# A change to a kernel

A Trainium2 kernel in raw Bass. Each change is traced through the code before it is run; then its result is given, and at the end why.

## The inputs

From the reference program:

~~~python
kernel_name = 'mk_seq_preln_d1_jaxref_r8_c0f7f3'
~~~

The reference program's inputs, by name, type and shape:

~~~text
L0_attn_x: float32 [4, 512, 128]
L0_attn_W_rvk: float32 [384, 128]
L0_attn_W_out: float32 [128, 128]
L0_attn_time_decay: float32 [128]
L0_attn_time_first: float32 [128]
L0_ffn_Wqkv: float32 [6, 128, 3072]
L0_ffn_q_scale: float32 [6, 64]
L0_ffn_k_scale: float32 [6, 64]
L0_ffn_Wo: float32 [6, 1024, 128]
L0_ffn_ln_g: float32 [6, 128]
L0_ffn_ln_b: float32 [6, 128]
L0_ffn_W1: float32 [6, 128, 682]
L0_ffn_b1: float32 [6, 682]
L0_ffn_W2: float32 [6, 341, 128]
L0_ffn_b2: float32 [6, 128]
~~~

## The kernel

This version passes the check below. Parts that the changes do not touch are left out, as marked.

~~~python
from contextlib import ExitStack
import numpy as np
import concourse.bass as bass
from concourse import mybir
F32 = mybir.dt.float32
F32R = mybir.dt.float32r
BF16 = mybir.dt.bfloat16
I32 = mybir.dt.int32
ALU = mybir.AluOpType
ACT = mybir.ActivationFunctionType
AX = mybir.AxisListType
P = 128
BATCH, SEQ = 4, 512
DEPTH, HEADS, DH, WINDOW = 6, 16, 64, 32
INNER = HEADS * DH
NBLK = SEQ // P
NWIN = P // WINDOW
ITEMS = DEPTH * BATCH
BLOCKS = ITEMS * NBLK
CHUNK = 512
HPC = CHUNK // DH
QK_CHUNKS = 2 * INNER // CHUNK
# ... lines 23 to 25 left out
DIM_INNER = int(P * 4 * 2 / 3)
HID = [P, P, DIM_INNER - 2 * P]
NHID = len(HID)
QK_SCALE = 8.0
EPS = 1e-5
# ... lines 31 to 33 left out
    ident = np.eye(P, dtype=np.float32)
    center = (np.eye(P) - 1.0 / P).astype(np.float32)
    half = np.arange(0, DH, 2, dtype=np.float32)
# ... lines 37 to 60 left out
def need(eng, sem, value, most=None):
    value = value if most is None else min(value, most)
    if value > 0:
        eng.wait_ge(sem, value)
class Chain:
    def __init__(self, eng, sem, base=0):
        self.eng, self.sem, self.count, self.base = eng, sem, 0, base
# ... lines 68 to 76 left out
        self.hi, self.lo = sb("w_hi", [P, self.SLOTS, CHUNK], F32R), sb("w_lo", [P, self.SLOTS, CHUNK], F32R)
# ... lines 78 to 100 left out
    for kind, src in ((0, q_scale), (2, k_scale)):
        rows, swap = qk_rows[:, layer % 2, kind, :], qk_rows[:, layer % 2, kind + 1, :]
        for dst, lo, hi in ((rows, 0, DH), (swap[:, 0:h], h, DH), (swap[:, h:DH], 0, h)):
            sp.dma_start(dst, src[layer:layer + 1, lo:hi].to_broadcast([P, hi - lo])).then_inc(loaded, 16)
def build(nc, x, w_rvk, w_out, time_decay, time_first, w_qkv, q_scale, k_scale, w_o, ln_g, ln_b,
          w_1, b_1, w_2, b_2, ident_in, center_in, rot_in, mask_in, out):
    x_res_dram = nc.dram_tensor("x_res_scratch", (P, BATCH, SEQ), F32, kind="Internal").ap()
    with ExitStack() as whole:
# ... lines 109 to 112 left out
        bank = [whole.enter_context(nc.psum_tensor(f"bank{i}", [P, 512], F32)) for i in range(6)]
        wide = whole.enter_context(nc.psum_tensor("wide", [P, 2, 512], F32))
        bank += [wide[:, 0, :], wide[:, 1, :]]
        ident = sb("ident", [P, P])
        center = sb("center", [P, P])
        mean_col = sb("mean_col", [P, 1])
        x_state = sb("x_state", [P, BATCH, SEQ])
        vecs = sb("vecs", [P, 2 * NHID + 3, DEPTH])
        B1_UP, B1_GATE, B2, LN_G, LN_B = 0, NHID, 2 * NHID, 2 * NHID + 1, 2 * NHID + 2
# ... lines 122 to 131 left out
def time_mixing(nc, weights, w_qkv, bank, x, w_rvk, w_out, time_decay, time_first, q_scale, k_scale,
# ... lines 133 to 136 left out
    with ExitStack() as ctx:
# ... lines 138 to 148 left out
        var, rstd, root_s, root_w = (sb(name, [P, BATCH * NBLK]) for name in ("var", "rstd", "root_s", "root_w"))
        var2, rstd2, nt2 = (sb(name, [P, 2, NBLK]) for name in ("var2", "rstd2", "nt2"))
        xn = sb("xn", [P, BATCH * NBLK, P])
# ... lines 152 to 154 left out
        xd, yd, e1, e2, f1, f2, rwkv, x_res, xc, xsq = (sb(name, [P, 2, SEQ]) for name in (
            "xd", "yd", "e1", "e2", "f1", "f2", "rwkv", "x_res", "xc", "xsq"))
# ... lines 157 to 165 left out
        xn_ready, xt_ready, xt_evac, k_ready, v_ready, r_ready, k_evac, v_evac, er_ready = (
            sem(s) for s in ("xn_ready", "xt_ready", "xt_evac", "k_ready", "v_ready", "r_ready", "k_evac", "v_evac", "er_ready"))
# ... lines 168 to 175 left out
        def real(b):
            return 0 <= b < BATCH
# ... lines 178 to 317 left out
            def residual(b):
                if not real(b):
                    return
                p = b % 2
                dve.wait_ge(o_ready, b + 1)
                dve.wait_ge(xt_evac, 2 * b + 2)
                need(dve, stored[p], 16 * (b // 2))
                need(dve, cen_ready, b - 1)
                dve.tensor_tensor(x_res[:, p], bank[5][:], x_t[:, b], ALU.add).then_inc(res_ready, 1)
# ... lines 327 to 418 left out
            def take_centred(b):
                if not real(b):
                    return
                p = b % 2
                act.wait_ge(cen_ready, b + 1)
                need(act, xl_ready, b - 1)
                act.activation(xsq[:, p], bank[6][:], ACT.Square).then_inc(cen_evac, 1)
                act.copy(xc[:, p], bank[6][:]).then_inc(cen_evac, 1)
# ... lines 427 to 454 left out
        def _(pe):
# ... lines 456 to 478 left out
            def centre(b):
                if not real(b):
                    return
                p = b % 2
                pe.wait_ge(res_ready, b + 1)
                need(pe, xl_ready, b)
                pe.matmul(bank[6][:], center[:], x_res[:, p], start=True, stop=True).then_inc(cen_ready, 1)
                pe.wait_ge(cen_evac, 2 * b + 1)
                need(pe, seeded, b)
                for j in range(NBLK):
                    mm = pe.matmul(bank[7][:, j:j + 1], xsq[:, p, j * P:(j + 1) * P], mean_col[:], start=True, stop=True)
                mm.then_inc(st_ready, 1)
# ... lines 491 to 522 left out
            pe.wait_ge(loaded_v, 16 * (3 + 2 * NHID))
            pe.transpose(bank[1][:, 0:N_VEC], vec_rows[:], ident[0:N_VEC, 0:N_VEC]).then_inc(v_turned, 1)
            centre(BATCH - 1)
            widen(BATCH - 1)
def transformer(nc, bank, wide, weights, w_qkv, q_scale, k_scale, w_o, w_1, w_2, ident, center, mean_col, x_state, vecs, qk_rows,
                rot, mask_bf, ident_bf, vec_at, x_res_dram, out):
# ... lines 529 to 536 stand in the diff
    SINES = 3
    with ExitStack() as ctx:
# ... lines 539 to 544 left out
        xs = sb("xs", [P, SEQ])
# ... lines 546 to 549 left out
        squares = sb("squares", [P, 2, CHUNK])
        norm2, root_t, root_w = (sb(name, [P, NORMS + NBLK]) for name in ("norm2", "root_t", "root_w"))
        rnorm = sb("rnorm", [P, 2, NORMS + NBLK])
# ... lines 553 to 561 left out
        w_o_s = sb("w_o_s", [P, 2, PAIRS, P])
        w_2_s = sb("w_2_s", [P, NHID, P])
        w_1_hi, w_1_lo = sb("w_1_hi", [P, 2 * NHID, P], F32R), sb("w_1_lo", [P, 2 * NHID, P], F32R)
        xn_hi, xn_lo = sb("xn_hi", [P, SEQ], F32R), sb("xn_lo", [P, SEQ], F32R)
        x1, xs2, hidden = sb("x1", [P, 2, SEQ]), sb("xs2", [P, SEQ]), sb("hidden", [P, NHID, SEQ])
        xc = xn = sb("xc_xn", [P, SEQ])
        xsq = gated = sb("xsq_gated", [P, SEQ])
        x_res, o_nat = weights.raw[:, 0, :], weights.raw[:, 1, :].rearrange("p (j c) -> p j c", c=P)
        x_res_loaded, x1_full, out_turned, out_taken = sem("x_res_loaded"), sem("x1_full"), sem("out_turned"), sem("out_taken")
        out_stored = sem("out_stored")
        w_o_loaded, w_1_loaded, w_2_loaded = sem("w_o_loaded"), sem("w_1_loaded"), sem("w_2_loaded")
        w_1_rounded, w_1_split, rows_loaded, xn_copied = sem("w_1_rounded"), sem("w_1_split"), sem("rows_loaded"), sem("xn_copied")
        v_moved = sems("v_moved", NBLK)
        projected, qk_turned, scored, p_turned = sems("projected", 6), sems("qk_turned", 4), sem("scored"), sems("p_turned", 2)
        weighed, o_turned, wo_done = sems("weighed", 2), sems("o_turned", 2), sem("wo_done")
        centred, var_done, rstd_wide = sem("centred"), sem("var_done"), sem("rstd_wide")
        gate_ready, up_ready, y_ready = sem("gate_ready"), sem("up_ready"), sem("y_ready")
        rotated, summed, rooted = sems("rotated", 4), sems("summed", 4), sem("rooted")
        maxed, shifted, inverted, o_normed = sems("maxed", 2), sems("shifted", 2), sems("inverted", 2), sems("o_normed", 2)
        x1_done, var_taken, xn_scaled = sem("x1_done"), sem("var_taken"), sem("xn_scaled")
        hidden_ready, x2_done = sem("hidden_ready"), sem("x2_done")
        dve_seq, constants_ready = sem("dve_seq"), sem("constants_ready")
        v_taken, squared, qk_taken = sems("v_taken", 2), sems("squared", 4), sems("qk_taken", 4)
        exp_done, p_taken, o_taken = sems("exp_done", 2), sems("p_taken", 2), sems("o_taken", 2)
        xs_copied, xs2_ready, cen_taken = sem("xs_copied"), sem("xs2_ready"), sem("cen_taken")
        xn_ready, gelu_done = sem("xn_ready"), sem("gelu_done")
        added, normed, xs_ready = sems("added", 4), sems("normed", 4), sem("xs_ready")
        raw_used, tables_ready = weights.raw_used, weights.tables_ready
        def live(g):
            return 0 <= g < BLOCKS
        def real(item):
# ... lines 593 to 604 stand in the diff
        @block.sync
        def _(sp):
# ... lines 607 to 625 left out
            def load_x_res(m):
# ... lines 627 to 630 left out
                sp.wait_ge(w_1_split, 4 * DEPTH)
                sp.dma_start(x_res, x_res_dram[:, b, :]).then_inc(x_res_loaded, 16)
            def store(m):
                if not last(m):
                    return
# ... lines 636 to 644 stand in the diff
                    if t == NBLK - 2:
# ... lines 646 to 662 left out
                if t == 2:
                    load_x_res(item - 1)
# ... lines 665 to 671 stand in the diff
                if not real(item):
                    return
                cols = slice(part * SEQ // 2, (part + 1) * SEQ // 2)
                pool.wait_ge(xs_copied, 3 * (2 * item + part + 1))
                pool.tensor_tensor(xs_lo[:, cols], xs[:, cols],
                                   xs_hi[:, cols].bitcast(F32), ALU.subtract).then_inc(xs_ready, 1)
            def add(g, c):
                if not live(g):
                    return
                pool.wait_ge(rotated[c], g + 1)
                pool.tensor_tensor(qk[:, g % 2, c, :], qk[:, g % 2, c, :], qk_sin[:, (QK_CHUNKS * g + c) % SINES, :], ALU.add).then_inc(added[c], 1)
            def normalise(g, c):
                if not live(g):
                    return
                pool.wait_ge(rooted, g + 1)
                pool.wait_ge(added[c], g + 1)
                view = qk[:, g % 2, c, :].rearrange("p (h d) -> p h d", d=DH)
                pool.tensor_tensor(view, view, rnorm[:, g % 2, c * HPC:(c + 1) * HPC].unsqueeze(2)
                                   .to_broadcast([P, HPC, DH]), ALU.mult).then_inc(normed[c], 1)
            def split_xn(m):
                if not real(m):
                    return
                pool.wait_ge(xn_copied, 2 * (m + 1))
                pool.tensor_tensor(xn_lo[:], xn[:], xn_hi[:].bitcast(F32), ALU.subtract).then_inc(xn_ready, 1)
            def add_first_residual(m):
                if not last(m):
                    return
                b = m % BATCH
# ... lines 700 to 708 stand in the diff
                ending = item % BATCH == BATCH - 1 and layer + 1 < DEPTH and t == NBLK - 1
                opening = item % BATCH == 0 and 0 < layer < DEPTH and t == 0
# ... lines 711 to 755 left out
                if middle and t == 0:
                    pool.wait_ge(rows_loaded, 16 * 6 * (layer + 1))
# ... lines 758 to 763 stand in the diff
            for z in (xs[:, 0:1], k_t[:, :, 0:PAD], xs2[:, 0:1], v[0:PAD, 0, 0, :, :]):
                dve.memset(z, 0.0).then_inc(constants_ready, 1)
            for z in (w_1_hi, w_1_lo):
                for j in (NHID - 1, 2 * NHID - 1):
                    dve.tensor_scalar(z[:, j, HID[-1]:P], ident[:, HID[-1]:P], 0.0, 0.0, ALU.mult, ALU.add).then_inc(constants_ready, 1)
            dve.memset(v[:, :, 1, :, DH:DH + 1], 1.0).then_inc(constants_ready, 1)
            dve.wait_ge(constants_ready, N_CONST)
            def rotate(g, c):
# ... lines 772 to 788 left out
                dve.tensor_tensor(
# ... lines 790 to 792 left out
                    .to_broadcast([P, HPC, 2, DH // 2]), ALU.mult).then_inc(rotated[c], 1)
            def sum_squares(g, c):
# ... lines 795 to 797 left out
                dve.tensor_reduce(norm2[:, c * HPC:(c + 1) * HPC],
# ... lines 799 to 817 stand in the diff
                seq(dve.tensor_tensor(w, s, y, ALU.mult))
                seq(dve.scalar_tensor_tensor(s, w, -10.0 / 3.0, w, ALU.add, ALU.mult))
# ... lines 820 to 823 left out
            def maximum(g, r):
                if not live(g):
                    return
                dve.wait_ge(scored, 2 * (g + 1))
                dve.tensor_reduce(row_max[:, r, :], bank[4 + r][:].rearrange("p (s k) -> p s k", k=2 * WINDOW),
                                  AX.X, ALU.max).then_inc(maxed[r], 1)
            def shift(g, r):
                if not live(g):
                    return
                dve.wait_ge(maxed[r], g + 1)
                need(dve, p_turned[r], g - 1)
                dve.tensor_tensor(probs[:, g % 2, r, :].rearrange("p (s k) -> p s k", k=2 * WINDOW),
                                  bank[4 + r][:].rearrange("p (s k) -> p s k", k=2 * WINDOW),
                                  row_max[:, r, :].unsqueeze(2).to_broadcast([P, HPC, 2 * WINDOW]),
                                  ALU.subtract).then_inc(shifted[r], 1)
# ... lines 839 to 849 left out
            def residual(g):
                if not live(g):
                    return
                item, t = divmod(g, NBLK)
                cols = slice(P * t, P * (t + 1))
# ... lines 855 to 893 stand in the diff
                root(step - 1)
# ... lines 895 to 915 left out
                if t == 1:
# ... lines 917 to 922 stand in the diff
            def shift_tokens(item, part):
                if not real(item):
                    return
                xb = batch_slot(item)
                lo, hi = part * SEQ // 2, (part + 1) * SEQ // 2
                before, lo1 = 3 * (2 * item + part), max(lo, 1)
# ... lines 929 to 952 left out
            def take_qk(g, c):
                if not live(g):
                    return
                t = g % NBLK
                act.wait_ge(qk_turned[c], g + 1)
                need(act, scored, 2 * g)
                pairs = slice(4 * (c % 2), 4 * (c % 2) + 4)
                dst = q_t[:, pairs, :] if c < 2 else k_t[:, pairs, PAD + P * t:PAD + P * (t + 1)]
                act.copy(dst, bank[2 + c % 2][:].rearrange("p (h d) -> p h d", d=P)).then_inc(qk_taken[c], 1)
            def exponentiate(g, r):
                if not live(g):
                    return
                act.wait_ge(shifted[r], g + 1)
                act.activation(probs[:, g % 2, r, :], probs[:, g % 2, r, :], ACT.Exp, scale=QK_SCALE).then_inc(exp_done[r], 1)
            def take_probs(g, r):
                if not live(g):
                    return
                act.wait_ge(p_turned[r], g + 1)
                need(act, weighed[1], 2 * g)
                act.copy(p_t[:, r, :, :], bank[2 + r][:].rearrange("p (s q) -> p s q", q=P)).then_inc(p_taken[r], 1)
            def take_o(g, m):
                if not live(g):
                    return
                act.wait_ge(o_turned[m], g + 1)
                need(act, wo_done, g - 1)
# ... lines 978 to 1027 stand in the diff
                if t == 2:
                    shift_tokens(item + 1, 0)
# ... lines 1030 to 1054 left out
                if t == 0:
                    gelu(item - 2, 0)
# ... lines 1057 to 1062 stand in the diff
                if not live(g):
                    return
                item, t = divmod(g, NBLK)
                if t == 0:
                    pe.wait_ge(raw_used, W_CHUNKS * layer_of(item) + c + 1)
# ... lines 1068 to 1084 left out
            def turn_qk(g, c, before, value):
                if not live(g):
                    return
                pe.wait_ge(normed[c], g + 1)
                need(pe, before, value)
                for j in range(4):
                    mm = pe.transpose(bank[2 + c % 2][:, j * P:(j + 1) * P],
                                      qk[:, g % 2, c, j * P:(j + 1) * P], ident[:])
                mm.then_inc(qk_turned[c], 1)
            def score(g, step):
# ... lines 1095 to 1097 left out
                for c in range(QK_CHUNKS):
                    pe.wait_ge(qk_taken[c], g + 1)
# ... lines 1100 to 1115 stand in the diff
                for s in range(2):
                    for place in range(NWIN):
                        w = 2 * (place % 2) + place // 2
                        col = (NWIN * s + place) * 2 * WINDOW
                        for h in range(4):
                            pair = 4 * s + h
                            for r in range(2):
                                row = slice(DH * r, DH * (r + 1))
                                mm = pe.matmul(bank[4 + r][WINDOW * h:WINDOW * (h + 1), col:col + 2 * WINDOW],
                                               q_t[row, pair, WINDOW * w:WINDOW * (w + 1)],
                                               k_t[row, pair, tok + WINDOW * w:tok + WINDOW * w + 2 * WINDOW],
# ... lines 1127 to 1142 stand in the diff
            def weigh(g, m):
                if not live(g):
# ... lines 1145 to 1153 left out
                for s in range(2):
                    for r in range(2):
                        quad = 2 * s + r
                        for h in range(4):
                            for w in range(2):
                                row = slice(2 * WINDOW * w, 2 * WINDOW * (w + 1))
                                mm = pe.matmul(wide[WINDOW * h:WINDOW * (h + 1), w, quad * (DH + 1):(quad + 1) * (DH + 1)],
                                               p_t[row, r, 2 * s + m, WINDOW * h:WINDOW * (h + 1)],
# ... lines 1162 to 1174 stand in the diff
                                          o[:, m, w, 2 * s:2 * s + 2, :].rearrange("p r d -> p (r d)"), ident[:])
                mm.then_inc(o_turned[m], 1)
            def merge_heads(g):
# ... lines 1178 to 1181 left out
                pe.wait_ge(o_taken[0], g + 1)
                pe.wait_ge(o_taken[1], g + 1)
                need(pe, shifted[0], g + 2, BLOCKS)
                need(pe, x1_done, g)
                for p in range(PAIRS):
# ... lines 1187 to 1250 stand in the diff
                turn_qk(step - 2, 0, qk_taken[2], step - 1)
# ... lines 1252 to 1255 left out
                project(step, Q1)
# ... lines 1257 to 1273 stand in the diff
                    turn_out(item - 2)
# ... lines 1275 to 1278 left out
                weigh(step - 2, 0)
# ... lines 1280 to 1285 stand in the diff
def kernel(**inputs):
# ... lines 1287 to 1302 left out
~~~

## The check

Each version is built for the chip and then run in the instruction-level simulator with its race detector on. The run must end, and the outputs must be finite and agree with the reference within bounds. A version can fail by a data race, a semaphore race, a deadlock, NaN or inf, wrong values, a read of memory that it has not written, or a refusal by the build. The simulator fills memory that was never written with NaN and refuses most reads of bytes that still belong to an earlier tile.

## Change 1, to the kernel above

~~~diff
--- before.py
+++ after.py
@@ -529,8 +529,9 @@
     B1_UP, B1_GATE, B2, LN_G, LN_B = vec_at
     V0, Q0, Q1, K0, K1, V1 = range(6)
     QK_OF = {Q0: 0, Q1: 1, K0: 2, K1: 3}
-    TAIL_STEPS = 10
-    STEPS = BLOCKS + TAIL_STEPS
+    PART = SEQ // 2
+    OPEN = ITEMS - 2
+    TAILS = ITEMS + 1
     PAD = WINDOW
     NORMS = QK_CHUNKS * HPC
     N_CONST = 9
@@ -593,12 +594,27 @@
             return 0 <= item < ITEMS
         def layer_of(item):
             return item // BATCH
+        def tail_layer(n):
+            return min(n, ITEMS - 1) // BATCH
+        def cols_of(n):
+            return slice(0, SEQ) if n < ITEMS - 1 else slice(PART * (n - ITEMS + 1), PART * (n - ITEMS + 2))
+        def width_of(n):
+            return SEQ if n < ITEMS - 1 else PART
+        def up_bank(n):
+            return bank[4] if n < OPEN or n == TAILS - 1 else bank[0]
+        def gate_bank(n):
+            return bank[5] if n < OPEN or n == TAILS - 1 else bank[1]
+        def hid_count(n, j):
+            return NHID * n + j + 1 if n < ITEMS - 1 else NHID * (ITEMS - 1) + 2 * j + n - ITEMS + 2
         def last(item):
-            return ITEMS - BATCH <= item < ITEMS
+            return ITEMS - BATCH <= item < ITEMS - 1
+        def xsq_of(n):
+            return xsq if n < ITEMS - 1 else squares[:, 0, :]
+        def o_nat_of(n):
+            lo = PART * (n - ITEMS + 1)
+            return o_nat if n < ITEMS - 1 else squares[:, 1, lo:lo + PART].rearrange("p (j c) -> p j c", c=P)
         def batch_slot(item):
-            return x_state[:, item % BATCH, :]
-        def root_count(g):
-            return g + 1 if live(g) else BLOCKS + 1
+            return x_state[:, min(item, ITEMS - 1) % BATCH, :]
         def bank_of(c):
             return bank[c % 2]
         block = ctx.enter_context(nc.Block())
@@ -636,9 +652,14 @@
                 b = m % BATCH
                 sp.wait_ge(out_taken, b + 1)
                 sp.dma_start(out[b].rearrange("(j p) c -> p j c", p=P), o_nat).then_inc(out_stored, 16)
+            def store_part(n):
+                part = n - ITEMS + 1
+                sp.wait_ge(out_taken, BATCH + part)
+                sp.dma_start(out[BATCH - 1, PART * part:PART * (part + 1)].rearrange("(j p) c -> p j c", p=P),
+                             o_nat_of(n)).then_inc(out_stored, 16)
             load_w_o(0)
             load_w_2(0)
-            for step in range(STEPS):
+            for step in range(BLOCKS):
                 item, t = divmod(step, NBLK)
                 layer = layer_of(item + 1)
                 if (item + 1) % BATCH == 0 and layer < DEPTH and t >= NBLK - 2:
@@ -665,7 +686,13 @@
                     store(item - 2)
                 if item % BATCH == 1 and 1 <= layer_of(item) < DEPTH and t == 2:
                     load_w_2(layer_of(item))
-            sp.wait_ge(out_stored, 16 * BATCH)
+            sp.wait_ge(xs_ready, 2 * ITEMS)
+            sp.wait_ge(x1_full, BATCH - 1)
+            sp.dma_start(xs[:], x_res_dram[:, BATCH - 1, :]).then_inc(x_res_loaded, 16)
+            store(OPEN)
+            store_part(ITEMS - 1)
+            store_part(TAILS - 1)
+            sp.wait_ge(out_stored, 16 * (BATCH + 1))
         @block.gpsimd
         def _(pool):
             def split_tokens(item, part):
@@ -700,9 +727,15 @@
                 pool.wait_ge(x_res_loaded, 16 * (b + 1))
                 pool.wait_ge(xs2_ready, 2 * (m + 1))
                 pool.tensor_tensor(x1[:, m % 2, :], x1[:, m % 2, :], x_res, ALU.add).then_inc(x1_full, 1)
+            def add_first_residual_part(n):
+                cols = cols_of(n)
+                pool.wait_ge(x_res_loaded, 16 * BATCH)
+                pool.wait_ge(xs2_ready, 2 * (n + 1))
+                x1_part = x1[:, (ITEMS - 1) % 2, cols]
+                pool.tensor_tensor(x1_part, x1_part, xs[:, cols], ALU.add).then_inc(x1_full, 1)
             split_tokens(0, 0)
             split_tokens(0, 1)
-            for step in range(STEPS):
+            for step in range(BLOCKS):
                 item, t = divmod(step, NBLK)
                 layer = layer_of(item)
                 middle = item % BATCH == 2 and layer + 1 < DEPTH
@@ -758,6 +791,16 @@
                     weights.make_tables(pool, layer + 1, qk_rows, rot)
                 if middle and t in (2, 3):
                     split_weights(layer + 1, t - 2)
+            g = BLOCKS - 1
+            add(g, 2)
+            add_first_residual(OPEN)
+            normalise(g, 2)
+            normalise(g, 3)
+            normalise(g, 0)
+            normalise(g, 1)
+            split_xn(OPEN)
+            add_first_residual_part(ITEMS - 1)
+            add_first_residual_part(TAILS - 1)
         @block.vector
         def _(dve):
             seq = Chain(dve, dve_seq)
@@ -799,19 +842,23 @@
                                   squares[:, c % 2, :].rearrange("p (h d) -> p h d", d=DH),
                                   AX.X, ALU.add).then_inc(summed[c], 1)
             def root(g):
+                if not live(g):
+                    return
                 item, t = divmod(g, NBLK)
                 with_var = t == NBLK - 1 and real(item - 1)
-                if not live(g) and not with_var:
-                    return
-                cols = slice(0 if live(g) else NORMS, NORMS + NBLK if with_var else NORMS)
-                x, y = norm2[:, cols], rnorm[:, g % 2, cols]
-                s, w = root_t[:, cols], root_w[:, cols]
-                if live(g):
-                    for c in range(QK_CHUNKS):
-                        dve.wait_ge(summed[c], g + 1)
-                    need(dve, normed[1], g - 1)
+                for c in range(QK_CHUNKS):
+                    dve.wait_ge(summed[c], g + 1)
+                need(dve, normed[1], g - 1)
                 if with_var:
                     dve.wait_ge(var_taken, item)
+                inverse_root(g % 2, slice(0, NORMS + NBLK if with_var else NORMS))
+            def root_part(n):
+                lo = NORMS + PART // P * (n - ITEMS + 1)
+                dve.wait_ge(var_taken, n + 1)
+                inverse_root(n % 2, slice(lo, lo + PART // P))
+            def inverse_root(slot, cols):
+                x, y = norm2[:, cols], rnorm[:, slot, cols]
+                s, w = root_t[:, cols], root_w[:, cols]
                 seq(dve.tensor_scalar(x, x, 1e-24, None, ALU.max))
                 seq(dve.tensor_scalar(y.bitcast(I32), x.bitcast(I32), -0.5, float(0x5F3759DF), ALU.mult, ALU.add))
                 seq(dve.tensor_tensor(s, x, y, ALU.mult))
@@ -855,39 +902,51 @@
                 dve.wait_ge(wo_done, g + 1)
                 dve.tensor_tensor(x1[:, item % 2, cols], bank[4][:, 0:P], batch_slot(item)[:, cols],
                                   ALU.add).then_inc(x1_done, 1)
-            def take_var(m):
-                if not real(m):
-                    return
-                dve.wait_ge(var_done, m + 1)
-                dve.tensor_scalar(norm2[:, NORMS:], bank[4][:, 0:NBLK], EPS, None, ALU.add).then_inc(var_taken, 1)
-            def scale_xn(m):
-                if not real(m):
-                    return
-                dve.wait_ge(rstd_wide, m + 1)
-                dve.wait_ge(cen_taken, 2 * (m + 1))
-                need(dve, up_ready, NHID * m)
-                dve.scalar_tensor_tensor(xn[:], xc[:], vecs[:, LN_G, layer_of(m):layer_of(m) + 1], bank[4][:],
-                                         ALU.mult, ALU.mult).then_inc(xn_scaled, 1)
-            def gate(m, j):
-                if not real(m):
-                    return
-                n = HID[j]
-                dve.wait_ge(gelu_done, NHID * m + j + 1)
-                dve.wait_ge(up_ready, NHID * m + j + 1)
-                need(dve, y_ready, m)
-                dve.scalar_tensor_tensor(hidden[0:n, j, :], bank[4][0:n, :],
-                                         vecs[0:n, B1_UP + j, layer_of(m):layer_of(m) + 1],
-                                         gated[0:n, :], ALU.add, ALU.mult).then_inc(hidden_ready, 1)
-            def finish_item(m):
-                if not real(m):
-                    return
-                dve.wait_ge(y_ready, m + 1)
-                dve.wait_ge(x1_done, NBLK * (m + 1))
-                if last(m):
-                    dve.wait_ge(x1_full, m % BATCH + 1)
-                dve.scalar_tensor_tensor(batch_slot(m), bank[5][:], vecs[:, B2, layer_of(m):layer_of(m) + 1],
-                                         x1[:, m % 2, :], ALU.add, ALU.add).then_inc(x2_done, 1)
-            for step in range(STEPS):
+            def take_var(n):
+                if n < 0:
+                    return
+                dve.wait_ge(var_done, n + 1)
+                if n < ITEMS - 1:
+                    dst, src = norm2[:, NORMS:], bank[4][:, 0:NBLK]
+                else:
+                    lo = NORMS + PART // P * (n - ITEMS + 1)
+                    dst, src = norm2[:, lo:lo + PART // P], bank[5][:, PART:PART + PART // P]
+                dve.tensor_scalar(dst, src, EPS, None, ALU.add).then_inc(var_taken, 1)
+            def scale_xn(n):
+                if n < 0:
+                    return
+                cols = cols_of(n)
+                dve.wait_ge(rstd_wide, n + 1)
+                dve.wait_ge(cen_taken, 2 * (n + 1))
+                need(dve, up_ready, NHID * min(n, ITEMS - 1))
+                dve.scalar_tensor_tensor(xn[:, cols], xc[:, cols], vecs[:, LN_G, tail_layer(n):tail_layer(n) + 1],
+                                         up_bank(n)[:, 0:width_of(n)], ALU.mult, ALU.mult).then_inc(xn_scaled, 1)
+            def split_xn_part(n):
+                cols = cols_of(n)
+                dve.wait_ge(xn_copied, 2 * (n + 1))
+                dve.tensor_tensor(xn_lo[:, cols], xn[:, cols], xn_hi[:, cols].bitcast(F32), ALU.subtract).then_inc(xn_ready, 1)
+            def gate(n, j):
+                if n < 0:
+                    return
+                rows, cols = slice(0, HID[j]), cols_of(n)
+                dve.wait_ge(gelu_done, hid_count(n, j))
+                dve.wait_ge(up_ready, hid_count(n, j))
+                need(dve, y_ready, min(n, ITEMS - 1))
+                dve.scalar_tensor_tensor(hidden[rows, j, cols], up_bank(n)[rows, 0:width_of(n)],
+                                         vecs[rows, B1_UP + j, tail_layer(n):tail_layer(n) + 1],
+                                         gated[rows, cols], ALU.add, ALU.mult).then_inc(hidden_ready, 1)
+            def finish_item(n):
+                if n < 0:
+                    return
+                cols, slot = cols_of(n), min(n, ITEMS - 1) % 2
+                dve.wait_ge(y_ready, n + 1)
+                dve.wait_ge(x1_done, min(NBLK * (n + 1), BLOCKS))
+                if n >= ITEMS - BATCH:
+                    dve.wait_ge(x1_full, n - (ITEMS - BATCH) + 1)
+                dve.scalar_tensor_tensor(batch_slot(n)[:, cols], gate_bank(n)[:, 0:width_of(n)],
+                                         vecs[:, B2, tail_layer(n):tail_layer(n) + 1],
+                                         x1[:, slot, cols], ALU.add, ALU.add).then_inc(x2_done, 1)
+            for step in range(BLOCKS):
                 item, t = divmod(step, NBLK)
                 if t == 1:
                     gate(item - 2, 1)
@@ -917,6 +976,42 @@
                     finish_item(item - 2)
                 sum_squares(step, 3)
                 normalise(step - 2, 0)
+            g, b, c = BLOCKS - 1, ITEMS - 1, TAILS - 1
+            root(g)
+            normalise(g - 2, 1)
+            maximum(g - 1, 0)
+            maximum(g - 1, 1)
+            shift(g - 1, 0)
+            scale_xn(OPEN)
+            shift(g - 1, 1)
+            residual(g - 2)
+            maximum(g, 0)
+            shift(g, 0)
+            maximum(g, 1)
+            shift(g, 1)
+            normalise(g - 1, 0)
+            normalise(g - 1, 1)
+            gate(OPEN, 0)
+            normalise(g, 0)
+            gate(OPEN, 1)
+            residual(g - 1)
+            normalise(g, 1)
+            gate(OPEN, 2)
+            take_var(b)
+            root_part(b)
+            residual(g)
+            finish_item(OPEN)
+            take_var(c)
+            root_part(c)
+            scale_xn(b)
+            scale_xn(c)
+            split_xn_part(b)
+            split_xn_part(c)
+            for j in range(NHID):
+                gate(b, j)
+                gate(c, j)
+            finish_item(b)
+            finish_item(c)
         @block.scalar
         def _(act):
             half = P // 2
@@ -978,50 +1073,70 @@
                 dst = o_t[:, g % 2, :, :].rearrange("p a (w m q) -> p w m a q", w=2, q=WINDOW)
                 act.copy(dst[:, :, m, :, :],
                          bank[2 + m][:].rearrange("p (w a q) -> p w a q", w=2, q=WINDOW)).then_inc(o_taken[m], 1)
-            def shift_tail(m):
-                if not real(m):
-                    return
-                act.wait_ge(x1_done, NBLK * (m + 1))
-                need(act, centred, m)
-                act.copy(xs2[0:half, :], x1[0:half, m % 2, :]).then_inc(xs2_ready, 1)
-                act.copy(xs2[half:P, 1:SEQ], x1[half:P, m % 2, 0:SEQ - 1]).then_inc(xs2_ready, 1)
-            def take_centred(m):
-                if not real(m):
-                    return
-                act.wait_ge(centred, m + 1)
-                need(act, hidden_ready, NHID * m)
-                need(act, up_ready, NHID * m)
-                act.activation(xsq[:], bank[5][:], ACT.Square).then_inc(cen_taken, 1)
-                act.copy(xc[:], bank[5][:]).then_inc(cen_taken, 1)
-            def bias_xn(m):
-                if not real(m):
-                    return
-                act.wait_ge(xn_scaled, m + 1)
-                bias = vecs[:, LN_B, layer_of(m):layer_of(m) + 1]
-                act.activation(xn_hi[:], xn[:], ACT.Identity, bias=bias).then_inc(xn_copied, 1)
-                act.wait_ge(xn_copied, 2 * m + 1)
-                act.activation(xn[:], xn[:], ACT.Identity, bias=bias).then_inc(xn_copied, 1)
-            def gelu(m, j):
-                if not real(m):
-                    return
-                n = HID[j]
-                act.wait_ge(gate_ready, NHID * m + j + 1)
+            def shift_tail(n):
+                if n < 0:
+                    return
+                need(act, centred, min(n, ITEMS - 1))
+                if n < ITEMS - 1:
+                    act.wait_ge(x1_done, NBLK * (n + 1))
+                    upper, lower = slice(0, SEQ), slice(1, SEQ)
+                elif n == ITEMS - 1:
+                    act.wait_ge(x1_done, BLOCKS - PART // P)
+                    upper, lower = slice(0, PART), slice(1, PART + 1)
+                else:
+                    act.wait_ge(x1_done, BLOCKS)
+                    upper, lower = slice(PART, SEQ), slice(PART + 1, SEQ)
+                src = x1[:, min(n, ITEMS - 1) % 2, :]
+                act.copy(xs2[0:half, upper], src[0:half, upper]).then_inc(xs2_ready, 1)
+                act.copy(xs2[half:P, lower], src[half:P, lower.start - 1:lower.stop - 1]).then_inc(xs2_ready, 1)
+            def take_centred(n):
+                if n < 0:
+                    return
+                act.wait_ge(centred, n + 1)
+                if n < ITEMS - 1:
+                    need(act, hidden_ready, NHID * n)
+                    need(act, up_ready, NHID * n)
+                else:
+                    act.wait_ge(summed[2], BLOCKS)
+                    act.wait_ge(xn_ready, ITEMS - 1)
+                src = bank[5][:, 0:width_of(n)]
+                act.activation(xsq_of(n)[:, cols_of(n)], src, ACT.Square).then_inc(cen_taken, 1)
+                act.copy(xc[:, cols_of(n)], src).then_inc(cen_taken, 1)
+            def bias_xn(n):
+                if n < 0:
+                    return
+                cols = cols_of(n)
+                act.wait_ge(xn_scaled, n + 1)
+                bias = vecs[:, LN_B, tail_layer(n):tail_layer(n) + 1]
+                act.activation(xn_hi[:, cols], xn[:, cols], ACT.Identity, bias=bias).then_inc(xn_copied, 1)
+                act.wait_ge(xn_copied, 2 * n + 1)
+                act.activation(xn[:, cols], xn[:, cols], ACT.Identity, bias=bias).then_inc(xn_copied, 1)
+            def gelu(n, j):
+                if n < 0:
+                    return
+                rows = slice(0, HID[j])
+                act.wait_ge(gate_ready, hid_count(n, j))
                 if j == 0:
-                    act.wait_ge(var_done, m + 1)
-                need(act, hidden_ready, NHID * m + j)
-                act.activation(gated[0:n, :], bank[5][0:n, :], ACT.Gelu,
-                               bias=vecs[0:n, B1_GATE + j, layer_of(m):layer_of(m) + 1]).then_inc(gelu_done, 1)
-            def take_out(m):
-                if not last(m):
-                    return
-                b = m % BATCH
-                act.wait_ge(out_turned, b + 1)
-                need(act, out_stored, 16 * b)
-                act.copy(o_nat.rearrange("p j c -> p (j c)"), bank[5][:]).then_inc(out_taken, 1)
+                    act.wait_ge(var_done, n + 1)
+                    need(act, hidden_ready, NHID * min(n, ITEMS - 1))
+                else:
+                    act.wait_ge(hidden_ready, hid_count(n, j - 1))
+                act.activation(gated[rows, cols_of(n)], gate_bank(n)[rows, 0:width_of(n)], ACT.Gelu,
+                               bias=vecs[rows, B1_GATE + j, tail_layer(n):tail_layer(n) + 1]).then_inc(gelu_done, 1)
+            def take_out(n):
+                if n < ITEMS - BATCH:
+                    return
+                k = n - (ITEMS - BATCH)
+                act.wait_ge(out_turned, k + 1)
+                if n < ITEMS - 1:
+                    need(act, out_stored, 16 * k)
+                else:
+                    act.wait_ge(summed[3], BLOCKS)
+                act.copy(o_nat_of(n).rearrange("p j c -> p (j c)"), gate_bank(n)[:, 0:width_of(n)]).then_inc(out_taken, 1)
             act.wait_ge(constants_ready, N_CONST)
             shift_tokens(0, 0)
             shift_tokens(0, 1)
-            for step in range(STEPS):
+            for step in range(BLOCKS):
                 item, t = divmod(step, NBLK)
                 if t == 1:
                     gelu(item - 2, 1)
@@ -1057,6 +1172,43 @@
                 square(step, 3)
                 take_qk(step - 1, 2)
                 take_v(step, 1)
+            g, b, c = BLOCKS - 1, ITEMS - 1, TAILS - 1
+            take_qk(g - 1, 1)
+            take_qk(g - 1, 0)
+            take_o(g - 2, 0)
+            take_o(g - 2, 1)
+            exponentiate(g - 1, 0)
+            take_qk(g, 2)
+            take_qk(g, 3)
+            bias_xn(OPEN)
+            exponentiate(g - 1, 1)
+            take_qk(g, 0)
+            take_qk(g, 1)
+            take_probs(g - 1, 0)
+            take_probs(g - 1, 1)
+            shift_tail(b)
+            exponentiate(g, 0)
+            exponentiate(g, 1)
+            take_o(g - 1, 0)
+            take_o(g - 1, 1)
+            gelu(OPEN, 0)
+            take_probs(g, 0)
+            take_probs(g, 1)
+            take_centred(b)
+            gelu(OPEN, 1)
+            take_o(g, 0)
+            gelu(OPEN, 2)
+            take_o(g, 1)
+            shift_tail(c)
+            take_centred(c)
+            take_out(OPEN)
+            bias_xn(b)
+            bias_xn(c)
+            for j in range(NHID):
+                gelu(b, j)
+                gelu(c, j)
+            take_out(b)
+            take_out(c)
         @block.tensor
         def _(pe):
             def project(g, c):
@@ -1100,16 +1252,16 @@
                 need(pe, x1_done, g - 1)
                 need(pe, shifted[0], g)
                 need(pe, shifted[1], g)
+                if t == 0 and step < BLOCKS:
+                    need(pe, xn_scaled, item - 1)
+                if t == 1 and step < BLOCKS:
+                    need(pe, hidden_ready, NHID * (item - 1))
+                if t == 2:
+                    need(pe, x2_done, item - 1)
+                if t == 3:
+                    need(pe, cen_taken, 2 * item)
                 if t == 0:
-                    need(pe, xn_scaled, item - 1, ITEMS)
-                if t == 1:
-                    need(pe, hidden_ready, NHID * (item - 1), NHID * ITEMS)
-                if t == 2:
-                    need(pe, x2_done, item - 1, ITEMS)
-                if t == 3:
-                    need(pe, cen_taken, 2 * item, 2 * ITEMS)
-                if t == 0:
-                    need(pe, var_taken, item - 1, ITEMS)
+                    need(pe, var_taken, item - 1)
                 for r in range(2):
                     pe.matmul(bank[4 + r][:], ident_bf[:], mask_bf[:, min(g % NBLK, 1), :], start=True, stop=True)
                 tok = P * (g % NBLK)
@@ -1127,16 +1279,11 @@
                                                start=False, stop=True, skip_group_check=True)
                                 if s == 1 and place == NWIN - 1 and h == 3:
                                     mm.then_inc(scored, 1)
-            def turn_probs(g, r):
+            def turn_probs(g, r, before, value):
                 if not live(g):
                     return
                 pe.wait_ge(exp_done[r], g + 1)
-                if r == 0:
-                    need(pe, o_taken[0], g)
-                else:
-                    need(pe, qk_taken[3], g + 2, BLOCKS)
-                    if g + 2 > BLOCKS:
-                        need(pe, o_taken[1], g)
+                need(pe, before, value)
                 for j in range(4):
                     mm = pe.transpose(bank[2 + r][:, j * P:(j + 1) * P], probs[:, g % 2, r, j * P:(j + 1) * P], ident[:])
                 mm.then_inc(p_turned[r], 1)
@@ -1162,13 +1309,11 @@
                                                v[row, t, m, 8 * s + 2 * h + r, :], start=True, stop=True)
                                 if quad == 3 and h == 3:
                                     mm.then_inc(weighed[m], 1)
-            def turn_o(g, m):
+            def turn_o(g, m, before, value):
                 if not live(g):
                     return
                 pe.wait_ge(o_normed[m], g + 1)
-                need(pe, qk_taken[m], g + 2, BLOCKS)
-                if g + 2 > BLOCKS:
-                    pe.wait_ge(p_taken[m], g + 1)
+                need(pe, before, value)
                 for w in range(2):
                     for s in range(2):
                         mm = pe.transpose(bank[2 + m][:, (2 * w + s) * P:(2 * w + s + 1) * P],
@@ -1187,64 +1332,89 @@
                     mm = pe.matmul(bank[4][:, 0:P], w_o_s[:, layer % 2, p, :], o_t[:, g % 2, p, :],
                                    start=(p == 0), stop=(p == PAIRS - 1))
                 mm.then_inc(wo_done, 1)
-            def centre(m):
-                if not real(m):
-                    return
-                pe.wait_ge(xs2_ready, 2 * (m + 1))
-                need(pe, shifted[1], NBLK * (m + 1) + 1, BLOCKS)
-                need(pe, x2_done, m, ITEMS)
-                need(pe, out_taken, m - (ITEMS - BATCH), BATCH)
-                pe.matmul(bank[5][:], center[:], xs2[:], start=True, stop=True).then_inc(centred, 1)
-            def variance(m):
-                if not real(m):
-                    return
-                pe.wait_ge(cen_taken, 2 * (m + 1))
-                need(pe, x1_done, NBLK * (m + 1) + 1, BLOCKS)
-                for j in range(NBLK):
-                    mm = pe.matmul(bank[4][:, j:j + 1], xsq[:, j * P:(j + 1) * P], mean_col[:], start=True, stop=True)
+            def centre(n):
+                if n < 0:
+                    return
+                pe.wait_ge(xs2_ready, 2 * (n + 1))
+                need(pe, shifted[1], NBLK * (n + 1) + 1, BLOCKS)
+                if n < ITEMS - 1:
+                    need(pe, x2_done, n)
+                    need(pe, out_taken, n - (ITEMS - BATCH))
+                elif n == TAILS - 1:
+                    pe.wait_ge(var_taken, n)
+                pe.matmul(bank[5][:, 0:width_of(n)], center[:], xs2[:, cols_of(n)], start=True, stop=True).then_inc(centred, 1)
+            def variance(n):
+                if n < 0:
+                    return
+                pe.wait_ge(cen_taken, 2 * (n + 1))
+                if n < ITEMS - 1:
+                    need(pe, x1_done, NBLK * (n + 1) + 1)
+                    dst = bank[4][:, 0:NBLK]
+                else:
+                    dst = bank[5][:, PART:PART + PART // P]
+                squares_t = xsq_of(n)[:, cols_of(n)]
+                for j in range(width_of(n) // P):
+                    mm = pe.matmul(dst[:, j:j + 1], squares_t[:, j * P:(j + 1) * P], mean_col[:], start=True, stop=True)
                 mm.then_inc(var_done, 1)
-            def widen_rstd(m):
-                if not real(m):
-                    return
-                g = NBLK * (m + 1) + NBLK - 1
-                pe.wait_ge(rooted, root_count(g))
-                for j in range(NBLK):
-                    mm = pe.transpose(bank[4][:, j * P:(j + 1) * P],
-                                      rnorm[:, g % 2, NORMS + j:NORMS + j + 1].to_broadcast([P, P]), ident[:])
+            def widen_rstd(n):
+                if n < 0:
+                    return
+                if n < ITEMS - 1:
+                    count, slot, lo = NBLK * (n + 2), (NBLK * (n + 2) - 1) % 2, NORMS
+                else:
+                    count, slot, lo = BLOCKS + n - ITEMS + 2, n % 2, NORMS + PART // P * (n - ITEMS + 1)
+                pe.wait_ge(rooted, count)
+                if n == ITEMS - 1:
+                    pe.wait_ge(hidden_ready, NHID * n)
+                if n == TAILS - 1:
+                    pe.wait_ge(x1_done, BLOCKS)
+                for j in range(width_of(n) // P):
+                    mm = pe.transpose(up_bank(n)[:, j * P:(j + 1) * P],
+                                      rnorm[:, slot, lo + j:lo + j + 1].to_broadcast([P, P]), ident[:])
                 mm.then_inc(rstd_wide, 1)
-            def expand(m, j):
-                if not real(m):
+            def expand(n, j):
+                if n < 0:
                     return
                 if j == 0:
-                    pe.wait_ge(w_1_split, 4 * (layer_of(m) + 1))
-                    pe.wait_ge(xn_ready, m + 1)
-                    need(pe, shifted[1], NBLK * (m + 2) - 1, BLOCKS)
-                    need(pe, x1_done, NBLK * (m + 2) - 2, BLOCKS)
+                    pe.wait_ge(w_1_split, 4 * (tail_layer(n) + 1))
+                    pe.wait_ge(xn_ready, n + 1)
+                    if n < OPEN:
+                        need(pe, shifted[1], NBLK * (n + 2) - 1)
+                        need(pe, x1_done, NBLK * (n + 2) - 2)
+                    if n == OPEN:
+                        pe.wait_ge(v_taken[1], BLOCKS)
+                    if n == ITEMS - 1:
+                        pe.wait_ge(out_taken, BATCH - 1)
                 else:
-                    pe.wait_ge(hidden_ready, NHID * m + j)
-                for dst, tile, signal in ((bank[5], NHID + j, gate_ready), (bank[4], j, up_ready)):
-                    pe.matmul(dst[:], w_1_hi[:, tile, :], xn_hi[:], start=True, stop=False)
-                    pe.matmul(dst[:], w_1_lo[:, tile, :], xn_hi[:], start=False, stop=False)
-                    pe.matmul(dst[:], w_1_hi[:, tile, :], xn_lo[:], start=False, stop=True).then_inc(signal, 1)
-            def contract(m):
-                if not real(m):
-                    return
-                pe.wait_ge(w_2_loaded, 32 * (layer_of(m) + 1))
-                pe.wait_ge(hidden_ready, NHID * (m + 1))
-                need(pe, shifted[1], NBLK * (m + 2), BLOCKS)
+                    pe.wait_ge(hidden_ready, hid_count(n, j - 1))
+                cols, width = cols_of(n), width_of(n)
+                for dst, tile, signal in ((gate_bank(n), NHID + j, gate_ready), (up_bank(n), j, up_ready)):
+                    pe.matmul(dst[:, 0:width], w_1_hi[:, tile, :], xn_hi[:, cols], start=True, stop=False)
+                    pe.matmul(dst[:, 0:width], w_1_lo[:, tile, :], xn_hi[:, cols], start=False, stop=False)
+                    pe.matmul(dst[:, 0:width], w_1_hi[:, tile, :], xn_lo[:, cols], start=False, stop=True).then_inc(signal, 1)
+            def contract(n):
+                if n < 0:
+                    return
+                pe.wait_ge(w_2_loaded, 32 * (tail_layer(n) + 1))
+                pe.wait_ge(hidden_ready, hid_count(n, NHID - 1))
+                if n < OPEN:
+                    need(pe, shifted[1], NBLK * (n + 2))
                 for j in range(NHID):
-                    n = HID[j]
-                    mm = pe.matmul(bank[5][:], w_2_s[0:n, j, :], hidden[0:n, j, :], start=(j == 0), stop=(j == NHID - 1))
+                    k = HID[j]
+                    mm = pe.matmul(gate_bank(n)[:, 0:width_of(n)], w_2_s[0:k, j, :], hidden[0:k, j, cols_of(n)],
+                                   start=(j == 0), stop=(j == NHID - 1))
                 mm.then_inc(y_ready, 1)
-            def turn_out(m):
-                if not last(m):
-                    return
-                pe.wait_ge(x2_done, m + 1)
-                need(pe, shifted[1], NBLK * (m + 2) + 1, BLOCKS)
-                for j in range(NBLK):
-                    mm = pe.transpose(bank[5][:, j * P:(j + 1) * P], batch_slot(m)[:, j * P:(j + 1) * P], ident[:])
+            def turn_out(n):
+                if n < ITEMS - BATCH:
+                    return
+                pe.wait_ge(x2_done, n + 1)
+                if n < OPEN:
+                    need(pe, shifted[1], NBLK * (n + 2) + 1)
+                state = batch_slot(n)[:, cols_of(n)]
+                for j in range(width_of(n) // P):
+                    mm = pe.transpose(gate_bank(n)[:, j * P:(j + 1) * P], state[:, j * P:(j + 1) * P], ident[:])
                 mm.then_inc(out_turned, 1)
-            for step in range(STEPS):
+            for step in range(BLOCKS):
                 item, t = divmod(step, NBLK)
                 project(step, V0)
                 project(step, Q0)
@@ -1257,17 +1427,17 @@
                 if t == 0:
                     widen_rstd(item - 2)
                 weigh(step - 3, 1)
-                turn_o(step - 3, 0)
+                turn_o(step - 3, 0, qk_taken[0], step - 1)
                 score(step - 2, step)
-                turn_o(step - 3, 1)
+                turn_o(step - 3, 1, qk_taken[1], step - 1)
                 project(step, K0)
                 project(step, K1)
                 turn_qk(step - 1, 3, o_taken[1], step - 2)
                 merge_heads(step - 3)
                 if t == 1:
                     contract(item - 2)
-                turn_probs(step - 2, 0)
-                turn_probs(step - 2, 1)
+                turn_probs(step - 2, 0, o_taken[0], step - 2)
+                turn_probs(step - 2, 1, qk_taken[3], step)
                 if t == 0:
                     expand(item - 2, 0)
                 if t == 2:
@@ -1280,6 +1450,51 @@
                 turn_qk(step - 1, 1, p_taken[1], step - 1)
                 if t == 0:
                     expand(item - 2, 1)
+            g, b, c = BLOCKS - 1, ITEMS - 1, TAILS - 1
+            turn_qk(g - 1, 0, qk_taken[2], g)
+            weigh(g - 2, 1)
+            score(g - 1, BLOCKS)
+            turn_o(g - 2, 0, qk_taken[0], g)
+            turn_o(g - 2, 1, qk_taken[1], g)
+            widen_rstd(OPEN)
+            turn_qk(g, 2, o_taken[0], g - 1)
+            turn_qk(g, 3, o_taken[1], g - 1)
+            merge_heads(g - 2)
+            turn_qk(g, 0, qk_taken[2], g + 1)
+            turn_qk(g, 1, qk_taken[3], g + 1)
+            turn_probs(g - 1, 0, qk_taken[0], g + 1)
+            turn_probs(g - 1, 1, qk_taken[1], g + 1)
+            score(g, BLOCKS)
+            weigh(g - 1, 0)
+            expand(OPEN, 0)
+            weigh(g - 1, 1)
+            turn_o(g - 1, 0, p_taken[0], g)
+            turn_o(g - 1, 1, p_taken[1], g)
+            centre(b)
+            turn_probs(g, 0, o_taken[0], g)
+            turn_probs(g, 1, o_taken[1], g)
+            weigh(g, 0)
+            merge_heads(g - 1)
+            expand(OPEN, 1)
+            weigh(g, 1)
+            turn_o(g, 0, p_taken[0], g + 1)
+            turn_o(g, 1, p_taken[1], g + 1)
+            expand(OPEN, 2)
+            variance(b)
+            merge_heads(g)
+            contract(OPEN)
+            centre(c)
+            turn_out(OPEN)
+            variance(c)
+            widen_rstd(b)
+            widen_rstd(c)
+            for j in range(NHID):
+                expand(b, j)
+                expand(c, j)
+            contract(b)
+            contract(c)
+            turn_out(b)
+            turn_out(c)
 _INS = ["L0_attn_x", "L0_attn_W_rvk", "L0_attn_W_out", "L0_attn_time_decay", "L0_attn_time_first",
         "L0_ffn_Wqkv", "L0_ffn_q_scale", "L0_ffn_k_scale", "L0_ffn_Wo", "L0_ffn_ln_g", "L0_ffn_ln_b",
         "L0_ffn_W1", "L0_ffn_b1", "L0_ffn_W2", "L0_ffn_b2"]
~~~

### Trace

1. Hunks in order, with SEQ=512, BLOCKS=96, ITEMS=24, OPEN=22, TAILS=25, PART=256.
- Constants: `STEPS` goes, and every loop runs 96 steps.
- Helpers: item 23 becomes tails 23 (cols 0:256) and 24 (256:512). Tails 22 and 23 use bank 0 (up) and bank 1 (gate); 24 uses banks 4 and 5. `xsq_of` and `o_nat_of` use `squares` for 23 and 24.
- SP: x_res of batch 3 goes into `xs`; there are two half stores.
- Pool: a written-out tail and half residual adds.
- DVE: `inverse_root`, `root_part`, half-width tail functions, `split_xn_part`, a tail.
- ACT: halves of every tail function, a tail.
- PE: score waits, `before, value` arguments, halves, a tail.

2. Counts. `hid_count(22,j)` is 67, 68, 69; `hid_count(23,j)` is 70, 72, 74; `hid_count(24,j)` is 71, 73, 75. The DVE issues `gate(b, j)` then `gate(c, j)`, and ACT issues gelu in the same alternation, so numbers match issue order. `rooted` reaches 96 in `root(95)`, then 97 and 98; `BLOCKS + n - ITEMS + 2` gives 97 and 98. The increment itself is in left-out lines. `out_taken` is 3 for tail 22, then 4 and 5, and `BATCH + part` asks 4 and 5.

3. Does the x_res load into `xs` destroy tokens? `sp.wait_ge(xs_ready, 2 * ITEMS)` is 48, reached by the last pool split, which itself waited for all `xs_copied` increments. `x1_full >= 3` means the 48 of `x_res_loaded` was consumed before the fourth load. Both half adds wait for 64. Closed.

4. Halves of `xs2` and x1. `shift_tail(23)` waits `x1_done >= 94`, so cols 0:256 exist. It writes xs2 upper rows 0:256 and lower rows 1:257. `shift_tail(24)` writes 256:512 and 257:512 from x1 256:511. Lower column 256 needs x1 column 255, which the first part copied before `add_first_residual_part(23)` (`xs2_ready >= 48`) changes it. `centre(23)` reads only 0:256, so the second shift cannot disturb it. The second add waits for 50.

5. Bank 5. `centre(23)` waits `shifted[1] >= 96`, so scores are gone. `variance(23)` writes cols 256:258 after `cen_taken >= 48`. Can `centre(24)` meet the DVE read of those columns? It has `pe.wait_ge(var_taken, n)` with n=24, and `take_var(23)` is the 24th increment. `start=True` clears flags over the bank but, by the Trainium skill's PSUM page, not data, and nothing accumulates across them. `variance(24)` waits for 50. `expand(24,0)` follows `xn_ready >= 25`, which lies behind `take_var(24)` and `rooted` 98.

6. Banks 0 and 1. `widen_rstd(22)` writes bank 0 after `rooted >= 96`; `root(95)` waits on `summed[3]`, behind K1's square, with the K1 rotation earlier in the vector queue as far as the printed order suggests. `expand(22,0)` adds `v_taken[1] >= 96` for bank 1. `widen_rstd(23)` waits `hidden_ready >= 69`, the last DVE read of bank 0 for 22. `expand(23,0)` waits `out_taken >= 3`, the ACT read of bank 1. `turn_out(23)` waits `x2_done >= 24`. No collision remains.

7. Bank 4. `score(94,96)` and `score(95,96)` wait `var_taken >= 23`; dropping the `xn_scaled` wait is right because tail 22 widens in bank 0. `score(95)` wants `x1_done >= 94`, given by `residual(93)` after `merge_heads(93)`. `widen_rstd(24)` waits `x1_done >= 96`.

8. `rnorm` and `norm2`. `root_part(23)` overwrites slot 1, cols 32:34, which `widen_rstd(22)` reads. The DVE passed `scale_xn(OPEN)` with `rstd_wide >= 23` earlier, so that read is over. `root_part(24)` uses slot 0, cols 34:36, and `widen_rstd(24)` reads exactly those.

9. `xc` and `xn` are one buffer. Does `take_centred(23)` overwrite xn while the pool splits it? `act.wait_ge(xn_ready, ITEMS - 1)` is 23, the pool's `split_xn(22)`. `xn_hi` and `xn_lo` are rewritten only after `up_ready >= 69`, inside `scale_xn`. DVE increments of `xn_ready` (24, 25) follow the pool's 23 through this chain.

10. `squares`. Slot 0 waits `summed[2] >= 96`, slot 1 waits `summed[3] >= 96`. Half outputs use disjoint columns 0:256 and 256:512 of slot 1, so the two stores need no mutual wait; the final 80 counts all five.

11. Hang trace. PE `turn_qk(94,0)`, `weigh(93,1)`, `score(94)` lead to DVE `shift(94,0)`. DVE then waits for `widen_rstd(22)`, which needs only `root(95)`. ACT takes q/k 95 after `scored >= 190`. PE `score(95)` needs `residual(93)`, which comes from `merge_heads(93)`. `expand(22,0)` needs ACT `bias_xn(22)` and the pool's split, both ahead. `weigh(94,1)` then lets `normalise(94,1)` precede `gate(22,0)`. `expand(22,1)` needs that gate; ACT passes `take_centred(23)` since `centre(23)` was issued earlier.

12. Continuing: `turn_o(95,1)` needs `normalise(95,1)`, after `gate(22,1)`, whose producers are issued. ACT `gelu(22,2)` precedes `take_o(95,1)`, and `expand(22,2)` precedes `merge_heads(95)` on PE, so neither circles. `contract(22)` needs `gate(22,2)`; `centre(24)` needs `residual(95)`, ahead of `finish_item(22)` on DVE. `turn_out(22)` precedes `variance(24)`, and ACT issues `take_centred(24)` before `take_out(22)`. All advance.

13. Pool tail: `add(g, 2)` appears, but `add(g, 3)`, `add(g, 0)` and `add(g, 1)` do not, while `normalise(g, 3)` waits `added[3] >= 96`. The loop lines that place those adds are left out, so this cannot be settled, and no printed line shows one missing.

14. Bank 2/3 arguments. `turn_probs(94,1)` waits `qk_taken[1] >= 96`, matching `turn_qk(95,1)`; `turn_o(95,m)` waits `p_taken[m] >= 96`; `turn_probs(95,m)` waits `o_taken[m] >= 95`. Each names the prior tenant.

15. Weighing: no printed line yields a fault. The riskiest new access is bank 5 shared by `centre(24)` and the variance columns, closed by `pe.wait_ge(var_taken, n)`. The remaining doubt is the unseen placement of the pool adds. The forecast is that the check is met.

Verdict before the run: it passes the check (chance of passing: 77 in 100).

### Result

The version passed the check.

## Why change 1 passed

A near version failed with a data race:

~~~text
RaceCondition: Single-core race (core 0)
READ(w_o_s) without proper synchronization with prior op WRITE(w_o_s) that updates w_o_loaded to 112, but this READ only waited on w_o_loaded >= 96. The prior op is SDMA packets on HWDGE queue of SP (qSPDynamicHW) engines 0,1,2,3,4,5,6,7,8,9,10,11,12,13,14,15 (#288 on engine 0).
Prior Instruction I-1311 :  SP DMACopy wait:S[wo_done]>=64 out=[dt.float32@w_o_s_set+1024:[[2048, 128], [128, 8], [1, 128]]] in=[dt.float32@in_L0_ffn_Wo_set+655360:[[128, 128], [16384, 8], [1, 128]]] queue=qSPDynamicHW mode=Copy oob_is_err=True cce_op=AluOpType.bypass single_packet=False ant_dge_precooked=True  update:S[w_o_loaded]+=16
[cut]
~~~

From that version to this one (the hunks that bear on the fault; 8 others are left out):

~~~diff
--- before.py
+++ after.py
@@ -594,5 +594,7 @@
             return 0 <= item < ITEMS
         def layer_of(item):
-            return min(item // BATCH, DEPTH - 1)
+            return item // BATCH
+        def tail_layer(n):
+            return min(n, ITEMS - 1) // BATCH
         def cols_of(n):
             return slice(0, SEQ) if n < ITEMS - 1 else slice(PART * (n - ITEMS + 1), PART * (n - ITEMS + 2))
~~~

The easiest place to break is the layer number of the half tails. Tail 24 is no real item, so it needs a clamped layer: 24 // 4 = 6, while `vecs` holds layers 0 to 5. The version clamps only in `tail_layer`; `layer_of` stays `item // BATCH`, because the SP loop uses it as a stop test.

That test is `layer = layer_of(item + 1)` with `(item + 1) % BATCH == 0 and layer < DEPTH and t >= NBLK - 2`. At item 23 it gives 6 and loads nothing. In the near version `min(item // BATCH, DEPTH - 1)` gives 5, so the branch opens again.

The message fits. Six loads bring `w_o_loaded` to 96; the blamed write brings it to 112, a seventh. Its source offset 655360 is 5 × 131072, layer 5, and its destination +1024 is slot 1, which layer 5 uses. Its wait, `wo_done` >= 64, covers only layers 0 to 3. The reader, likely a `merge_heads` matmul of layer 5, waited only for 96. The load's own call is left out.

The deciding rule comes from the message: a read must be ordered with the DMA that rewrites its bytes. The Trainium skill's DMA page makes the full completion count that order.

The trace in hindsight. The forecast was right. Steps 3 to 12 and 14 decided it, by closing the buffers, banks, counts and queue order of the new tails. The trace never examined `tail_layer` against `layer_of`, so the near version's fault was not ruled out by it. Step 3 did examine the `x1_full` wait before the fourth x_res load. Step 13 rested on left-out lines about `add(g, 3)`, `add(g, 0)` and `add(g, 1)`; the pass settles in the simulator that these are issued. Step 6 partly leaned on the unprinted vector order before `root(95)`, and no race was reported there. Nothing was run on a chip.

To carry over. When a loop's index helper is clamped to serve extra tail pieces, check every other caller that compares its result with the upper bound, since the clamp can reopen a branch and reissue a load over a buffer still being read.
